# A change to a kernel

A Trainium2 kernel in Tile for eight cores. Each change is traced through the code before it is run; then its result is given, and at the end why.

## The inputs

From the reference program:

~~~python
kernel_name = 'mk_sandwich_d1_jaxref_r4_893377'
~~~

The reference program's inputs, by name, type and shape, before any split over the cores:

~~~text
L0_attn_x: bfloat16 [16, 512, 256]
L0_attn_qkv_w: bfloat16 [256, 768]
L0_attn_qkv_b: bfloat16 [768]
L0_attn_rq_w: bfloat16 [256, 64]
L0_attn_rq_b: bfloat16 [64]
L0_attn_rkv_w: bfloat16 [256, 128]
L0_attn_rkv_b: bfloat16 [128]
L0_attn_rout_w: bfloat16 [64, 256]
L0_attn_rout_b: bfloat16 [256]
L0_attn_out_w: bfloat16 [256, 256]
L0_attn_out_b: bfloat16 [256]
L0_attn_gl_w: bfloat16 [16, 1]
L0_attn_gr_w: bfloat16 [16, 1]
L0_ffn_gate_w: bfloat16 [8, 256]
L0_ffn_w_gate: bfloat16 [8, 256, 352]
L0_ffn_w_up: bfloat16 [8, 256, 352]
L0_ffn_w_down: bfloat16 [8, 352, 256]
L0_ffn_sw_gate: bfloat16 [256, 704]
L0_ffn_sw_up: bfloat16 [256, 704]
L0_ffn_sw_down: bfloat16 [704, 256]
~~~

## The kernel

This version passes the check below.

~~~python
import concourse.bass as bass
from concourse.replica_groups import PhysicalAddress, get_dma_mask_from_physical, logical_to_physical_core_id
import concourse.tile as tile
from concourse import mybir
BF = mybir.dt.bfloat16
F32 = mybir.dt.float32
I32 = mybir.dt.int32
U32 = mybir.dt.uint32
U16 = mybir.dt.uint16
A = mybir.AluOpType
ACT = mybir.ActivationFunctionType
X = mybir.AxisListType.X
NT = 8
EPS = 1e-5
def input_shard_spec():
    return {"L0_attn_x": (("core_a", "core_b", "hbm"), None, None)}
def kernel(tc, ins, outs):
    nc = tc.nc
    V, S, G, T = nc.vector, nc.scalar, nc.gpsimd, nc.tensor
    sb = tc.sbuf_pool(name="sb", bufs=1)
    wk = tc.sbuf_pool(name="wk", bufs=2)
    ps_ = tc.psum_pool(name="ps", bufs=1)
    dr = tc.tile_pool(name="dram", bufs=1, space=bass.MemoryType.DRAM)
    with sb as sb, wk as wk, ps_ as psum, dr as dram:
        BANKS = {"A": 4, "L": 1, "V": 1, "M": 1, "N": 1}
        def bank(tag, dt=F32):
            return psum.tile([128, 512 if dt is F32 else 1024], dt, name="p" + tag, tag="p" + tag, bufs=BANKS[tag])
        turn = [0]
        def bankS(dt=F32):
            turn[0] += 1
            return bank("VLMN"[turn[0] % 4], dt)
        x = sb.tile([128, NT, 256], BF, name="x")
        xin = ins["L0_attn_x"].rearrange("b (t p) d -> p (b t) d", p=128)
        nc.sync.dma_start(out=x[:, 0:4], in_=xin[:, 0:4])
        attw = sb.tile([128, 3584], BF, name="attw", tag="hsw")
        wqkv = attw[:, 0:1536].rearrange("p (k f) -> p k f", k=2)
        nc.sync.dma_start(out=wqkv, in_=ins["L0_attn_qkv_w"].rearrange("(k p) f -> p k f", p=128))
        nc.sync.dma_start(out=x[:, 4:8], in_=xin[:, 4:8])
        wrq = sb.tile([128, 2, 64], BF, name="wrq")
        nc.sync.dma_start(out=wrq[:], in_=ins["L0_attn_rq_w"].rearrange("(k p) f -> p k f", p=128))
        wrkv = sb.tile([128, 2, 128], BF, name="wrkv")
        nc.sync.dma_start(out=wrkv[:], in_=ins["L0_attn_rkv_w"].rearrange("(k p) f -> p k f", p=128))
        brow = sb.tile([1, 768 + 64 + 128 + 256 + 32], BF, name="brow")
        O_RQ, O_RKV, O_OUT, O_GL, O_GR = 768, 832, 960, 1216, 1232
        nc.sync.dma_start(out=brow[:, 0:768], in_=ins["L0_attn_qkv_b"].rearrange("(o f) -> o f", o=1))
        nc.sync.dma_start(out=brow[:, O_RQ:O_RQ + 64], in_=ins["L0_attn_rq_b"].rearrange("(o f) -> o f", o=1))
        nc.sync.dma_start(out=brow[:, O_RKV:O_RKV + 128], in_=ins["L0_attn_rkv_b"].rearrange("(o f) -> o f", o=1))
        nc.sync.dma_start(out=brow[:, O_OUT:O_OUT + 256], in_=ins["L0_attn_out_b"].rearrange("(o f) -> o f", o=1))
        nc.sync.dma_start(out=brow[:, O_GL:O_GL + 16], in_=ins["L0_attn_gl_w"].rearrange("f o -> o f"))
        nc.sync.dma_start(out=brow[:, O_GR:O_GR + 16], in_=ins["L0_attn_gr_w"].rearrange("f o -> o f"))
        wro = sb.tile([128, 256], BF, name="wro")
        V.memset(wro[:], 0.0)
        for h in range(4):
            nc.sync.dma_start(out=wro[32 * h:32 * h + 16], in_=ins["L0_attn_rout_w"][16 * h:16 * h + 16, :])
        brr = attw[0:1, 2560:2816]
        nc.sync.dma_start(out=brr, in_=ins["L0_attn_rout_b"].rearrange("(o f) -> o f", o=1))
        wo = sb.tile([128, 2, 256], BF, name="wo")
        nc.sync.dma_start(out=wo[:], in_=ins["L0_attn_out_w"].rearrange("(k p) f -> p k f", p=128))
        gw = sb.tile([8, 256], BF, name="gw")
        nc.sync.dma_start(out=gw[:], in_=ins["L0_ffn_gate_w"][:, :])
        swg = sb.tile([128, 2, 704], BF, name="swg")
        swu = sb.tile([128, 2, 704], BF, name="swu")
        swd = sb.tile([128, 6, 256], BF, name="swd")
        weg = sb.tile([128, 8, 2, 352], BF, name="weg")
        weu = sb.tile([128, 8, 2, 352], BF, name="weu")
        wed = sb.tile([128, 8, 3, 256], BF, name="wed")
        def load_ffn():
            nc.sync.dma_start(out=swg[:], in_=ins["L0_ffn_sw_gate"].rearrange("(k p) f -> p k f", p=128))
            nc.sync.dma_start(out=swu[:], in_=ins["L0_ffn_sw_up"].rearrange("(k p) f -> p k f", p=128))
            nc.sync.dma_start(out=swd[:, 0:5], in_=ins["L0_ffn_sw_down"][0:640].rearrange("(k p) f -> p k f", p=128))
            nc.sync.dma_start(out=swd[0:64, 5], in_=ins["L0_ffn_sw_down"][640:704])
            nc.sync.dma_start(out=weg[:].rearrange("p e k f -> p (e k) f"), in_=ins["L0_ffn_w_gate"].rearrange("e (k p) f -> p (e k) f", p=128))
            nc.sync.dma_start(out=weu[:].rearrange("p e k f -> p (e k) f"), in_=ins["L0_ffn_w_up"].rearrange("e (k p) f -> p (e k) f", p=128))
            for j in range(2):
                nc.sync.dma_start(out=wed[:, :, j], in_=ins["L0_ffn_w_down"][:, 128 * j:128 * j + 128].rearrange("e p f -> p e f"))
            nc.sync.dma_start(out=wed[32:128, :, 2], in_=ins["L0_ffn_w_down"][:, 256:352].rearrange("e p f -> p e f"))
        xbuf = dram.tile([8192, 260], U16, name="xbuf")
        zrow = sb.tile([128, 260], U16, name="zrow")
        V.memset(zrow[:], 0)
        nc.sync.dma_start(out=xbuf[:].rearrange("(p r) c -> p r c", p=128), in_=zrow[:].unsqueeze(1).to_broadcast([128, 64, 260]))
        load_ffn()
        G.memset(wed[0:32, :, 2], 0.0)
        ones = sb.tile([128, 128], BF, name="ones")
        V.memset(ones[:], 1.0)
        onesf = sb.tile([128, 8], F32, name="onesf")
        V.memset(onesf[:], 1.0)
        ident = sb.tile([128, 128], BF, name="ident")
        G.affine_select(ident[:], ones[:, 0:128], pattern=[[1, 128]], compare_op=A.is_equal, fill=0.0, base=0, channel_multiplier=-1)
        zf = sb.tile([128, 16], BF, name="zf")
        V.memset(zf[:], 0.0)
        lmask = sb.tile([128, 16], BF, name="lmask")
        G.affine_select(lmask[:], zf[:], pattern=[[-8, 16]], compare_op=A.is_ge, fill=-1e30, base=-8, channel_multiplier=1)
        warm = wk.tile([1, 1], F32, name="warm")
        S.activation(warm[:], onesf[0:1, 0:1], ACT.Exp)
        onec = sb.tile([128, 1], F32, name="onec")
        V.memset(onec[:], 1.0)
        z0 = sb.tile([128, 1], F32, name="z0")
        G.affine_select(z0[:], onec[:], pattern=[[0, 1]], compare_op=A.is_equal, fill=0.0, base=0, channel_multiplier=1)
        z8 = sb.tile([128, 1], F32, name="z8")
        G.affine_select(z8[:], onec[:], pattern=[[0, 1]], compare_op=A.is_ge, fill=0.0, base=-8, channel_multiplier=1)
        pc = sb.tile([128, 16], BF, name="pc")
        V.memset(pc[:], 0.125)
        poolm = sb.tile([128, 16], BF, name="poolm")
        G.affine_select(poolm[:], pc[:], pattern=[[-8, 16]], compare_op=A.is_ge, fill=0.0, base=0, channel_multiplier=1)
        G.affine_select(poolm[:], poolm[:], pattern=[[8, 16]], compare_op=A.is_ge, fill=0.0, base=7, channel_multiplier=-1)
        mhalf = sb.tile([128, 8], F32, name="mhalf")
        V.memset(mhalf[:], -0.5)
        mv1 = sb.tile([128, NT, 2], F32, name="mv1")
        rs1 = sb.tile([128, NT], F32, name="rs1")
        xn = sb.tile([128, NT, 256], BF, name="xn", tag="xnm")
        def rstd(out, var):
            n = var.shape[-1]
            tmp = wk.tile([128, 8], F32, name="lnv", bufs=4)
            G.tensor_scalar(tmp[:, 0:n], var, EPS, None, A.add)
            return G.tensor_tensor(out, tmp[:, 0:n], mhalf[:, 0:n], A.pow)
        def ln1(b):
            for t in range(4 * b, 4 * b + 4):
                st = wk.tile([128, 6], F32, name="st", bufs=4)
                V.bn_stats(st[:], x[:, t])
                V.bn_aggr(mv1[:, t], st[:])
            rstd(rs1[:, 4 * b:4 * b + 4], mv1[:, 4 * b:4 * b + 4, 1])
            for t in range(4 * b, 4 * b + 4):
                V.tensor_scalar(xn[:, t], x[:, t], mv1[:, t, 0:1], rs1[:, t:t + 1], A.subtract, A.mult)
        ln1(0)
        wkp = attw[:, 1536:2560].rearrange("p (k e f) -> p k e f", k=2, e=2)
        V.memset(wkp, 0.0)
        bpad = wk.tile([1, 3, 256], BF, name="bpad", tag="k2c", bufs=1)
        V.memset(bpad[:], 0.0)
        V.tensor_copy(bpad[:, 0], brow[:, 0:256])
        for e in range(2):
            eng = (V, G)[e]
            for k in range(2):
                eng.tensor_copy(wkp[:, k, e].rearrange("p (h e d) -> p h e d", e=2, d=16)[:, :, e], wqkv[:, k, 256:512].rearrange("p (h e d) -> p h e d", e=2, d=16)[:, :, e])
            V.tensor_copy(bpad[:, 1 + e].rearrange("p (h e d) -> p h e d", e=2, d=16)[:, :, e], brow[:, 256:512].rearrange("p (h e d) -> p h e d", e=2, d=16)[:, :, e])
        pb = bankS()
        for j in range(6):
            T.matmul(pb[:, j:j + 1], lhsT=bpad[:].rearrange("p a f -> p (a f)")[:, j * 128:(j + 1) * 128], rhs=ones[0:1, 0:1], start=True, stop=True)
        bqk = sb.tile([128, 6], F32, name="bqk")
        V.tensor_copy(bqk[:], pb[:, 0:6])
        wrqp = sb.tile([128, 2, 4, 32], BF, name="wrqp")
        wrkp = sb.tile([128, 2, 4, 32], BF, name="wrkp")
        brp = sb.tile([1, 3, 4, 32], BF, name="brp")
        G.memset(wrqp[:], 0.0)
        G.memset(wrkp[:], 0.0)
        V.memset(brp[:], 0.0)
        wrvp = sb.tile([128, 2, 4, 32], BF, name="wrvp")
        G.memset(wrvp[:], 0.0)
        G.tensor_copy(wrvp[:, :, :, 0:16], wrkv[:, :, 64:128].rearrange("p k (h d) -> p k h d", d=16))
        G.tensor_copy(wrqp[:, :, :, 0:16], wrq[:].rearrange("p k (h d) -> p k h d", d=16))
        G.tensor_copy(wrkp[:, :, :, 0:16], wrkv[:, :, 0:64].rearrange("p k (h d) -> p k h d", d=16))
        V.tensor_copy(brp[:, 0, :, 0:16], brow[:, O_RQ:O_RQ + 64].rearrange("p (h d) -> p h d", d=16))
        V.tensor_copy(brp[:, 1, :, 0:16], brow[:, O_RKV:O_RKV + 64].rearrange("p (h d) -> p h d", d=16))
        V.tensor_copy(brp[:, 2, :, 0:16], brow[:, O_RKV + 64:O_RKV + 128].rearrange("p (h d) -> p h d", d=16))
        pb = bankS()
        for j in range(3):
            T.matmul(pb[:, j:j + 1], lhsT=brp[:, j].rearrange("p h d -> p (h d)"), rhs=ones[0:1, 0:1], start=True, stop=True)
        brqk = sb.tile([128, 3], F32, name="brqk")
        V.tensor_copy(brqk[:], pb[:, 0:3])
        xnT = sb.tile([128, 2, 1024], BF, name="xnT")
        qT = sb.tile([128, 2, 1024], BF, name="qT", tag="qy")
        kT = sb.tile([128, 2, 2, 1024], BF, name="kT", tag="ky")
        vx = sb.tile([128, NT, 16, 18], BF, name="vx")
        V.memset(vx[:, :, :, 17:18], 1.0)
        rqT = sb.tile([128, 1024], BF, name="rqT")
        poolT = sb.tile([128, 2, 128], BF, name="poolT")
        rkbd = sb.tile([128, 2, 4, 64], BF, name="rkbd")
        G.memset(rkbd[:], 0.0)
        rvbd = sb.tile([128, 2, 4, 64], BF, name="rvbd")
        G.memset(rvbd[:], 0.0)
        rvo = sb.tile([128, 2, 2, 272], BF, name="rvo")
        def own(b, dt=F32):
            return bank("A", dt) if b else bankS(dt)
        def stage_a(b):
            bs = slice(512 * b, 512 * b + 512)
            pt = own(b, BF)
            pp = own(b)
            for k in range(2):
                if k:
                    pt = own(b, BF)
                for i in range(4):
                    t = 4 * b + i
                    T.transpose(pt[:, i * 128:(i + 1) * 128], xn[:, t, k * 128:(k + 1) * 128], ident[:])
                    T.matmul(pp[:, k * 64 + i * 16:k * 64 + i * 16 + 16], lhsT=xn[:, t, k * 128:(k + 1) * 128], rhs=poolm[:], start=True, stop=True)
                S.copy(xnT[:, k, bs], pt[:, 0:512])
            V.tensor_copy(poolT[:, :, b * 64:(b + 1) * 64], pp[:, 0:128].rearrange("p (k l) -> p k l", k=2))
            for j in range(6):
                w, g = divmod(j, 2)
                pq = own(b)
                for k in range(2):
                    lw = wqkv[:, k, g * 128:(g + 1) * 128] if w == 0 else wkp[:, k, w - 1, g * 128:(g + 1) * 128]
                    T.matmul(pq[:], lhsT=lw, rhs=xnT[:, k, bs], start=(k == 0), stop=(k == 1))
                bias = bqk[:, j:j + 1]
                if w == 0:
                    S.activation(qT[:, g, bs], pq[:], ACT.Identity, bias=bias)
                else:
                    V.tensor_scalar(kT[:, w - 1, g, bs], pq[:], bias, None, A.add)
        def stage_v(b):
            bs = slice(512 * b, 512 * b + 512)
            for i in range(4):
                t = 4 * b + i
                pv = own(b)
                for k in range(2):
                    T.matmul(pv[:, 0:272], lhsT=xnT[:, k, t * 128:(t + 1) * 128], rhs=wve[:, k].rearrange("p h d -> p (h d)"), start=(k == 0), stop=False)
                T.matmul(pv[:, 0:272], lhsT=ones[:, 0:128], rhs=bvr[:], start=False, stop=True)
                S.copy(vx[:, t, :, 0:17], pv[:, 0:272].rearrange("p (h d) -> p h d", d=17))
            pr = own(b)
            for k in range(2):
                T.matmul(pr[:], lhsT=wrqp[:, k].rearrange("p h d -> p (h d)"), rhs=xnT[:, k, bs], start=(k == 0), stop=(k == 1))
            V.tensor_scalar(rqT[:, bs], pr[:], brqk[:, 0:1], None, A.add)
            pr = own(b)
            for k in range(2):
                T.matmul(pr[:, 0:64], lhsT=wrkp[:, k].rearrange("p h d -> p (h d)"), rhs=poolT[:, k, b * 64:(b + 1) * 64], start=(k == 0), stop=(k == 1))
            for h in range(4):
                V.tensor_scalar(rkbd[32 * h:32 * h + 32, b, h], pr[32 * h:32 * h + 32, 0:64], brqk[32 * h:32 * h + 32, 1:2], None, A.add)
            pr = own(b)
            for k in range(2):
                T.matmul(pr[:, 0:64], lhsT=wrvp[:, k].rearrange("p h d -> p (h d)"), rhs=poolT[:, k, b * 64:(b + 1) * 64], start=(k == 0), stop=(k == 1))
            for h in range(4):
                V.tensor_scalar(rvbd[32 * h:32 * h + 32, b, h], pr[32 * h:32 * h + 32, 0:64], brqk[32 * h:32 * h + 32, 2:3], None, A.add)
            for j in range(2):
                pr = own(b)
                T.matmul(pr[:, 0:272], lhsT=rvbd[:, b, 2 * j:2 * j + 2].rearrange("p h l -> p (h l)"), rhs=wroe[:].rearrange("p h d -> p (h d)"), start=True, stop=True)
                S.copy(rvo[:, b, j], pr[:, 0:272])
        stage_a(0)
        ln1(1)
        pb = bankS()
        T.matmul(pb[:, 0:32], lhsT=ones[0:1, 0:128], rhs=brow[:, O_GL:O_GL + 32], start=True, stop=True)
        glr = sb.tile([128, 32], F32, name="glr")
        V.tensor_copy(glr[:], pb[:, 0:32])
        def ext(dst, src, n, off):
            sv = src.rearrange("p (h d) -> p h d", d=16)
            tmp = wk.tile([128, 16, 16], F32, name="exttmp", tag="k2b", bufs=2)
            V.tensor_tensor(tmp[0:n], sv, glr[0:n, off:off + 16].unsqueeze(1).to_broadcast([n, 16, 16]), A.mult)
            red = wk.tile([128, 16], F32, name="extred")
            V.tensor_reduce(red[0:n], tmp[0:n], X, A.add)
            V.tensor_copy(dst[:, :, 16], red[0:n])
            V.tensor_copy(dst[:, :, 0:16], sv)
        wve = sb.tile([128, 2, 16, 17], BF, name="wve")
        for k in range(2):
            ext(wve[:, k], wqkv[:, k, 512:768], 128, 0)
        bve = attw[0:1, 2816:3088].rearrange("p (h d) -> p h d", d=17)
        ext(bve, brow[:, 512:768], 1, 0)
        wroe = sb.tile([128, 16, 17], BF, name="wroe")
        ext(wroe[:], wro[:], 128, 16)
        bre = attw[0:1, 3088:3360].rearrange("p (h d) -> p h d", d=17)
        ext(bre, brr, 1, 16)
        def spread(row, name):
            n = row.shape[-1]
            pb = bankS()
            T.matmul(pb[:, 0:n], lhsT=ones[0:1, 0:128], rhs=row, start=True, stop=True)
            r = sb.tile([128, n], BF, name=name)
            S.activation(r[:], pb[:, 0:n], ACT.Copy, scale=1.0 / 128)
            return r
        bvr = spread(attw[0:1, 2816:3088], "bvr")
        brer = spread(attw[0:1, 3088:3360], "brer")
        bor = spread(brow[:, O_OUT:O_OUT + 256], "bor")
        sums = sb.tile([128, NT, 16, 2], F32, name="sums")
        x2 = sb.tile([128, NT, 256], F32, name="x2")
        c1 = sb.tile([128, NT], F32, name="c1")
        xn2T = sb.tile([128, 2, 1024], BF, name="xn2T")
        xlg = sb.tile([128, NT, 8], F32, name="xlg")
        lgs = sb.tile([128, NT, 8], F32, name="lgs")
        rs2 = sb.tile([128, NT], F32, name="rs2")
        xrow = sb.tile([128, NT, 2, 260], U16, name="xrow")
        PT = sb.tile([128, 4, 16, 256], BF, name="PT", tag="big32")
        amask = sb.tile([128, 2, 256], BF, name="amask")
        V.memset(amask[:], 0.0)
        G.affine_select(amask[:, :, 0:128], amask[:, :, 0:128], pattern=[[0, 2], [1, 128]], compare_op=A.is_gt, fill=-3.0e38, base=0, channel_multiplier=-1)
        G.affine_select(amask[:, :, 128:256], amask[:, :, 128:256], pattern=[[0, 2], [-1, 128]], compare_op=A.is_ge, fill=-3.0e38, base=0, channel_multiplier=1)
        V.memset(amask[0:1, :, 128:129], -3.0e38)
        lm2 = sb.tile([128, 2, 4, 32], BF, name="lm2")
        V.memset(lm2[:], 0.0)
        V.memset(lm2[:, 0, :, 16:32], -1e30)
        V.tensor_copy(lm2[:, 0, :, 0:16], lmask[:].unsqueeze(1).to_broadcast([128, 4, 16]))
        V.tensor_copy(lm2[:, 1, :, 16:32], lmask[:].unsqueeze(1).to_broadcast([128, 4, 16]))
        pnz = sb.tile([128, 2, 8, 64], BF, name="pnz")
        G.memset(pnz[:], 0.0)
        def latent(p):
            b, i0 = p // 2, 2 * (p % 2)
            nl = 16 * (i0 + 2)
            ps = bank("L")
            psa = ps[:, 0:8 * nl].rearrange("p (a h l) -> p a h l", a=2, h=4)
            psv = ps[:, 0:8 * nl].rearrange("p (a l) -> p a l", a=8)
            for a in range(2):
                t = 2 * p + a
                T.matmul(psa[:, a], lhsT=rqT[:, t * 128:(t + 1) * 128], rhs=rkbd[:, b, :, 0:nl], start=(a == 0), stop=False)
            T.matmul(psv[:, :, nl - 32:nl], lhsT=ident[:], rhs=lm2[:].rearrange("p a h l -> p (a h) l"), start=False, stop=True)
            mx = wk.tile([128, 8], F32, name="lmx")
            V.tensor_reduce(mx[:], psv, X, A.max)
            dl = wk.tile([128, 8, 64], F32, name="ldl", tag="k2a", bufs=1)
            V.tensor_tensor(dl[:, :, 0:nl], psv, mx[:].unsqueeze(2).to_broadcast([128, 8, nl]), A.subtract)
            pl = wk.tile([128, 8, 64], BF, name="lp", tag="a1", bufs=2)
            S.activation(pl[:, :, 0:nl], dl[:, :, 0:nl], ACT.Exp, scale=0.25)
            sm = wk.tile([128, 8], F32, name="lsm")
            V.tensor_reduce(sm[:], pl[:, :, 0:nl], X, A.add)
            V.reciprocal(sm[:], sm[:])
            if i0 == 0:
                V.tensor_scalar(sm[:, 0:4], sm[:, 0:4], z8[:], None, A.mult)
                pn = pnz[:, b]
            else:
                pn = wk.tile([128, 8, 64], BF, name="lpn", tag="a2", bufs=2)[:]
            V.tensor_tensor(pn[:, :, 0:nl], pl[:, :, 0:nl], sm[:].unsqueeze(2).to_broadcast([128, 8, nl]), A.mult)
            pt = bank("L", BF)
            for j in range(4):
                T.transpose(pt[:, j * 128:(j + 1) * 128], pn[:, 2 * j:2 * j + 2].rearrange("p h l -> p (h l)"), ident[:])
            pT = wk.tile([128, 4, 128], BF, name="lpT", tag="a3", bufs=2)
            S.copy(pT[:].rearrange("p a q -> p (a q)"), pt[:, 0:512])
            rem = wk.tile([128, 2, 16, 16], F32, name="rem", bufs=4)
            rz = wk.tile([128, 2, 16], F32, name="rz", bufs=4)
            for a in range(2):
                pr = bank("L")
                for j in range(2):
                    T.matmul(pr[:, 0:272], lhsT=pT[:, 2 * a + j], rhs=rvo[:, b, j], start=(j == 0), stop=False)
                T.matmul(pr[:, 0:272], lhsT=ones[:, 0:128], rhs=brer[:], start=False, stop=True)
                prv = pr[:, 0:272].rearrange("p (h d) -> p h d", d=17)
                S.copy(rem[:, a], prv[:, :, 0:16])
                V.tensor_copy(rz[:, a], prv[:, :, 16])
            pt = bank("L", BF)
            for a in range(2):
                for k in range(2):
                    T.transpose(pt[:, (2 * a + k) * 128:(2 * a + k + 1) * 128], x[:, 2 * p + a, k * 128:(k + 1) * 128], ident[:])
            xT = wk.tile([128, 4, 128], BF, name="xT", bufs=1)
            S.copy(xT[:].rearrange("p a q -> p (a q)"), pt[:, 0:512])
            pl = bank("L")
            for a in range(2):
                for k in range(2):
                    T.matmul(pl[:, a * 16:a * 16 + 16], lhsT=xT[:, 2 * a + k], rhs=gwhl[:, k], start=(k == 0), stop=(k == 1))
            V.tensor_reduce(xlg[:, 2 * p:2 * p + 2], pl[:, 0:32].rearrange("p (a c e) -> p a e c", c=2, e=8), X, A.add)
            return rem, rz
        def scores(t):
            b, i = divmod(t, 4)
            w = 256 if i < 3 else 128
            for g in range(2):
                for sp in range(2):
                    onpe = True
                    pair = [bank("A")[:].rearrange("p (s q) -> p s q", s=2)[:, :, 0:w] for _ in range(2)]
                    if onpe:
                        for psv in pair:
                            T.matmul(psv, lhsT=ident[:], rhs=amask[:, :, 0:w], start=True, stop=False)
                    for e in range(2):
                        for si, psv in enumerate(pair):
                            r0 = 32 * (2 * sp + si)
                            T.matmul(psv[:, e], lhsT=kT[r0:r0 + 32, e, g, t * 128:(t + 1) * 128], rhs=qT[r0:r0 + 32, g, t * 128:t * 128 + w], start=not onpe, stop=e == 1 or not onpe)
                    h0 = 8 * g + 4 * sp
                    for si, psv in enumerate(pair):
                        S.activation(PT[:, t % 4, h0 + 2 * si:h0 + 2 * si + 2, 0:w], psv, ACT.Exp, scale=0.25)
                    d = PT[:, t % 4, h0:h0 + 4, 0:w]
                    if not onpe:
                        G.affine_select(d[:, :, 0:128], d[:, :, 0:128], pattern=[[0, 4], [1, 128]], compare_op=A.is_gt, fill=0.0, base=0, channel_multiplier=-1)
                        if w == 256:
                            G.affine_select(d[:, :, 128:256], d[:, :, 128:256], pattern=[[0, 4], [-1, 128]], compare_op=A.is_ge, fill=0.0, base=0, channel_multiplier=1)
                            G.memset(d[0:1, :, 128:129], 0.0)
        def evac(t, pv, lv):
            pvv = pv[:, 0:288].rearrange("p (h d) -> p h d", d=18)
            S.copy(lv, pvv[:, :, 0:16])
            S.copy(sums[:, t], pvv[:, :, 16:18])
            if t % 4 == 0:
                G.tensor_scalar(sums[:, t, :, 1], sums[:, t, :, 1], z0[:], None, A.add)
        def local_pv(t, lv):
            b, i = divmod(t, 4)
            pv = bank("V")
            for h in range(16):
                o = pv[:, h * 18:(h + 1) * 18]
                s = h
                if i > 0:
                    T.matmul(o, lhsT=PT[:, (t - 1) % 4, s, 128:256], rhs=vx[:, t - 1, h], start=True, stop=False)
                T.matmul(o, lhsT=PT[:, t % 4, s, 0:128], rhs=vx[:, t, h], start=(i == 0), stop=True)
            evac(t, pv, lv)
        def mix(p, lv, rem_):
            tt = slice(2 * p, 2 * p + 2)
            rem, rz = rem_
            r = wk.tile([128, 2, 16], F32, name="r")
            V.reciprocal(r[:], sums[:, tt, :, 1])
            z = wk.tile([128, 2, 16], F32, name="z")
            V.tensor_tensor(z[:], sums[:, tt, :, 0], r[:], A.mult)
            V.tensor_tensor(z[:], z[:], rz[:], A.add)
            e = wk.tile([128, 2, 16], F32, name="e")
            S.activation(e[:], z[:], ACT.Exp, scale=-1.0)
            gt = wk.tile([128, 2, 16], F32, name="gt")
            V.tensor_scalar(gt[:], e[:], 1.0, None, A.add)
            V.reciprocal(gt[:], gt[:])
            og = wk.tile([128, 2, 16], F32, name="og")
            V.tensor_scalar(og[:], gt[:], -1.0, 1.0, A.mult, A.add)
            V.tensor_tensor(r[:], r[:], gt[:], A.mult)
            t1 = wk.tile([128, 2, 16, 16], BF, name="t1", tag="a4", bufs=2)
            V.tensor_tensor(t1[:], lv[:], r[:].unsqueeze(3).to_broadcast([128, 2, 16, 16]), A.mult)
            t2 = wk.tile([128, 2, 16, 16], BF, name="t2", tag="a5", bufs=2)
            (V if p == 3 else G).tensor_tensor(t2[:], rem[:], og[:].unsqueeze(3).to_broadcast([128, 2, 16, 16]), A.mult)
            mx = wk.tile([128, 512], BF, name="mixed", tag="a6", bufs=2)
            V.tensor_tensor(mx[:], t1[:].rearrange("p a h d -> p (a h d)"), t2[:].rearrange("p a h d -> p (a h d)"), A.add)
            pt = bank("M", BF)
            for k in range(4):
                T.transpose(pt[:, k * 128:(k + 1) * 128], mx[:, k * 128:(k + 1) * 128], ident[:])
            mT = wk.tile([128, 4, 128], BF, name="mT", tag="a7", bufs=2)
            S.copy(mT[:].rearrange("p a q -> p (a q)"), pt[:, 0:512])
            pa = bank("M")
            for a in range(2):
                o = pa[:, a * 256:(a + 1) * 256]
                for k in range(2):
                    T.matmul(o, lhsT=mT[:, 2 * a + k], rhs=wo[:, k], start=(k == 0), stop=False)
                T.matmul(o, lhsT=ones[:, 0:128], rhs=bor[:], start=False, stop=True)
            pl = bank("N")
            for a in range(2):
                o = pl[:, a * 16:(a + 1) * 16]
                for k in range(2):
                    T.matmul(o, lhsT=mT[:, 2 * a + k], rhs=wghl[:, k].rearrange("p c e -> p (c e)"), start=(k == 0), stop=False)
                T.matmul(o, lhsT=ones[:, 0:128], rhs=wghl[:, 2].rearrange("p c e -> p (c e)"), start=False, stop=True)
            al = wk.tile([128, 2, 8], F32, name="al", bufs=3)
            V.tensor_reduce(al[:], pl[:, 0:32].rearrange("p (a c e) -> p a e c", c=2, e=8), X, A.add)
            return pa, al
        last_pow = [None]
        def stats(src, rs):
            st = wk.tile([128, 2, 6], F32, name="st2")
            mv = wk.tile([128, 2, 2], F32, name="mv2", bufs=6)
            for a in range(2):
                V.bn_stats(st[:, a], src(a))
                V.bn_aggr(mv[:, a], st[:, a])
            last_pow[0] = rstd(rs, mv[:, :, 1])
            return mv
        def norms(p, pa):
            pa, al = pa
            t0 = 2 * p
            rs = wk.tile([128, 2], F32, name="rs1a", bufs=3)
            mv = stats(lambda a: pa[:, a * 256:(a + 1) * 256], rs[:])
            for a in range(2):
                V.scalar_tensor_tensor(x2[:, t0 + a], pa[:, a * 256:(a + 1) * 256], rs[:, a:a + 1], x[:, t0 + a], A.mult, A.add)
            for a in range(2):
                V.scalar_tensor_tensor(lgs[:, t0 + a], al[:, a], rs[:, a:a + 1], xlg[:, t0 + a], A.mult, A.add)
            G.tensor_tensor(c1[:, t0:t0 + 2], mv[:, :, 0], rs[:], A.mult)
            mv = stats(lambda a: x2[:, t0 + a], rs2[:, t0:t0 + 2])
            for a in range(2):
                V.tensor_scalar(xrow[:, t0 + a, 0, 0:256].bitcast(BF), x2[:, t0 + a], mv[:, a, 0:1], rs2[:, t0 + a:t0 + a + 1], A.subtract, A.mult)
                V.tensor_copy(xrow[:, t0 + a, 1, 0:256], xrow[:, t0 + a, 0, 0:256])
            pf = bank("N", BF)
            for a in range(2):
                for k in range(2):
                    o = (2 * k + a) * 128
                    T.transpose(pf[:, o:o + 128], xrow[:, t0 + a, 0, k * 128:(k + 1) * 128].bitcast(BF), ident[:])
            S.copy(xn2T[:, :, p * 256:(p + 1) * 256], pf[:, 0:512].rearrange("p (a q) -> p a q", a=2))
        NB = 23
        iota8 = sb.tile([128, 8], F32, name="iota8")
        G.iota(iota8[:], pattern=[[1, 8]], base=0, channel_multiplier=0, allow_small_or_imprecise_dtypes=True)
        e1024 = sb.tile([128, 8], F32, name="e1024")
        G.iota(e1024[:], pattern=[[1024, 8]], base=0, channel_multiplier=0, allow_small_or_imprecise_dtypes=True)
        thr = sb.tile([128, 8, 8], F32, name="thr")
        G.iota(thr[:], pattern=[[0, 8], [128, 8]], base=0, channel_multiplier=0, allow_small_or_imprecise_dtypes=True)
        bio = sb.tile([128, NB], F32, name="bio")
        G.iota(bio[:], pattern=[[1, NB]], base=0, channel_multiplier=0, allow_small_or_imprecise_dtypes=True)
        prow = sb.tile([128, 1], F32, name="prow")
        G.iota(prow[:], pattern=[[0, 1]], base=0, channel_multiplier=1, allow_small_or_imprecise_dtypes=True)
        for t in range(NT):
            for c in range(2):
                G.iota(xrow[:, t, c, 256:258].bitcast(U32), pattern=[[0, 1]], base=1024 * c + 128 * t, channel_multiplier=1)
        ustr = sb.tile([128, 128], BF, name="ustr")
        G.affine_select(ustr[:], ones[:, 0:128], pattern=[[1, 128]], compare_op=A.is_gt, fill=0.0, base=0, channel_multiplier=-1)
        M = sb.tile([128, NT, 8], BF, name="M")
        pos = sb.tile([128, NT, 2], U32, name="pos")
        ybuf = dram.tile([2048, 256], BF, name="ybuf")
        scat = []
        def route(ts):
            n = len(ts)
            t0 = ts[0]
            tt = slice(t0, t0 + n)
            m8 = wk.tile([128, n, 8], F32, name="m8")
            i8 = wk.tile([128, n, 8], U32, name="i8")
            for j in range(n):
                V.max(m8[:, j], lgs[:, t0 + j])
                V.max_index(i8[:, j], m8[:, j], lgs[:, t0 + j])
            i8f = wk.tile([128, n, 2], F32, name="i8f")
            V.tensor_copy(i8f[:], i8[:, :, 0:2])
            M1 = wk.tile([128, n, 8], F32, name="M1")
            M2 = wk.tile([128, n, 8], F32, name="M2")
            ib = iota8[:].unsqueeze(1).to_broadcast([128, n, 8])
            V.tensor_tensor(M1[:], ib, i8f[:, :, 0:1].to_broadcast([128, n, 8]), A.is_equal)
            V.tensor_tensor(M2[:], ib, i8f[:, :, 1:2].to_broadcast([128, n, 8]), A.is_equal)
            V.tensor_tensor(M[:, tt], M1[:], M2[:], A.add)
            pr = bank("N")
            for j, t in enumerate(ts):
                o = pr[:, j * 8:j * 8 + 8]
                for u in range(t):
                    T.matmul(o, lhsT=ones[:, 0:128], rhs=M[:, u], start=(u == 0), stop=False)
                T.matmul(o, lhsT=ustr[:], rhs=M[:, t], start=(t == 0), stop=True)
            R = wk.tile([128, n, 8], F32, name="R")
            V.tensor_tensor(R[:], pr[:, 0:8 * n].rearrange("p (t e) -> p t e", e=8), e1024[:].unsqueeze(1).to_broadcast([128, n, 8]), A.add)
            V.tensor_tensor(M1[:], M1[:], R[:], A.mult)
            V.tensor_tensor(M2[:], M2[:], R[:], A.mult)
            pf_ = wk.tile([128, n, 2], F32, name="posf")
            V.tensor_reduce(pf_[:, :, 0], M1[:], X, A.add)
            V.tensor_reduce(pf_[:, :, 1], M2[:], X, A.add)
            V.tensor_copy(pos[:, tt], pf_[:])
            ex = wk.tile([128, n, 8], F32, name="ex")
            V.tensor_tensor(ex[:], m8[:], m8[:, :, 0:1].to_broadcast([128, n, 8]), A.subtract)
            V.tensor_tensor(ex[:], ex[:], rs2[:, tt].unsqueeze(2).to_broadcast([128, n, 8]), A.mult)
            S.activation(ex[:], ex[:], ACT.Exp)
            zz = wk.tile([128, n], F32, name="zz")
            V.tensor_reduce(zz[:], ex[:], X, A.add)
            den = wk.tile([128, n], F32, name="den")
            V.tensor_tensor(den[:], ex[:, :, 0], ex[:, :, 1], A.add)
            V.scalar_tensor_tensor(den[:], zz[:], 1e-20, den[:], A.mult, A.add)
            V.reciprocal(den[:], den[:])
            for c in range(2):
                V.scalar_tensor_tensor(xrow[:, tt, c, 258:260].bitcast(F32).rearrange("p t o -> p (t o)"), ex[:, :, c], 2.5, den[:], A.mult, A.mult)
        def dispatch(t):
            for c in range(2):
                ins_ = G.indirect_dma_start(out=xbuf[:], out_offset=bass.IndirectOffsetOnAxis(ap=pos[:, t, c:c + 1], axis=0), in_=xrow[:, t, c], in_offset=None, bounds_check=8191, oob_is_err=False)
                for o in scat:
                    tc.declare_no_dep(ins_.ins, o.ins, reason="rows of different assignments are different rows")
                scat.append(ins_)
        def slow_attention():
            mask2 = wk.tile([128, 2, 256], BF, name="mask2", bufs=1)
            V.memset(mask2[:], 0.0)
            G.affine_select(mask2[:, :, 0:128], mask2[:, :, 0:128], pattern=[[0, 2], [1, 128]], compare_op=A.is_ge, fill=-3.0e38, base=0, channel_multiplier=-1)
            V.memset(mask2[:, :, 0:1], -3.0e38)
            G.affine_select(mask2[:, :, 128:256], mask2[:, :, 128:256], pattern=[[0, 2], [-1, 128]], compare_op=A.is_gt, fill=-3.0e38, base=0, channel_multiplier=1)
            for t in range(NT):
                b, i = divmod(t, 4)
                p, a = divmod(t, 2)
                if a == 0:
                    lv = wk.tile([128, 2, 16, 16], F32, name="lv", bufs=2)
                w = 256 if i else 128
                lo = 0 if i else 128
                pv = bank("V")
                for hp in range(8):
                    g, s = divmod(hp, 4)
                    rows = slice(32 * s, 32 * s + 32)
                    ps = bank("A")[:].rearrange("p (e k) -> p e k", e=2)[:, :, 0:w]
                    for e in range(2):
                        T.matmul(ps[:, e], lhsT=qT[rows, g, t * 128:(t + 1) * 128], rhs=kT[rows, e, g, (t + 1) * 128 - w:(t + 1) * 128], start=(e == 0), stop=False)
                    T.matmul(ps, lhsT=ident[:], rhs=mask2[:, :, lo:256], start=False, stop=True)
                    mx = wk.tile([128, 2], F32, name="smx")
                    V.tensor_reduce(mx[:], ps, X, A.max)
                    G.tensor_scalar(mx[:], mx[:], -0.25, None, A.mult)
                    pe = wk.tile([128, 2, 256], BF, name="spe", tag="a6", bufs=2)
                    for e in range(2):
                        S.activation(pe[:, e, 0:w], ps[:, e], ACT.Exp, scale=0.25, bias=mx[:, e:e + 1])
                    if i == 0:
                        G.memset(pe[0:1, :, 0:w], 0.0)
                    pt = bank("M", BF)
                    n = w // 128
                    for e in range(2):
                        for j in range(n):
                            T.transpose(pt[:, (n * e + j) * 128:(n * e + j + 1) * 128], pe[:, e, j * 128:(j + 1) * 128], ident[:])
                    pT = wk.tile([128, 4, 128], BF, name="spT", tag="a7", bufs=2)
                    S.copy(pT[:, 0:2 * n].rearrange("p a q -> p (a q)"), pt[:, 0:2 * n * 128])
                    for e in range(2):
                        h = 2 * hp + e
                        for j in range(n):
                            T.matmul(pv[:, h * 18:(h + 1) * 18], lhsT=pT[:, n * e + j], rhs=vx[:, t - n + 1 + j, h], start=(j == 0), stop=(j == n - 1))
                evac(t, pv, lv[:, a])
                if a:
                    norms(p, mix(p, lv, latent(p)))
                    route([2 * p, 2 * p + 1])
                    dispatch(2 * p)
                    dispatch(2 * p + 1)
        def guard():
            mxs = wk.tile([128, 2], F32, name="mxs")
            V.tensor_reduce(mxs[:, 0:1], sums[:, :, :, 1], mybir.AxisListType.XY, A.max)
            V.tensor_reduce(mxs[:, 1:2], sums[:, :, :, 1], mybir.AxisListType.XY, A.min)
            bad = wk.tile([128, 2], F32, name="bad")
            V.tensor_scalar(bad[:, 0:1], mxs[:, 0:1], 1e30, None, A.is_gt)
            V.tensor_scalar(bad[:, 1:2], mxs[:, 1:2], 1e-30, None, A.is_lt)
            badb = wk.tile([128, 1], BF, name="badb")
            V.tensor_tensor(badb[:], bad[:, 0:1], bad[:, 1:2], A.add)
            pb = bank("L")
            T.matmul(pb[0:1, 0:1], lhsT=badb[:], rhs=ones[:, 0:1], start=True, stop=True)
            badi = sb.tile([1, 1], I32, name="badi")
            V.tensor_copy(badi[:], pb[0:1, 0:1])
            flag = nc.values_load(badi[0:1, 0:1], min_val=0, max_val=256)
            return flag
        stage_v(0)
        gm = wk.tile([8, 1], F32, name="gm", bufs=1)
        V.tensor_reduce(gm[:], gw[:], X, A.add)
        V.tensor_scalar(gm[:], gm[:], 1.0 / 256, None, A.mult)
        gwc = wk.tile([8, 256], F32, name="gwc", tag="k2b", bufs=2)
        V.tensor_scalar(gwc[:], gw[:], gm[:], None, A.subtract)
        g2 = wk.tile([8, 2, 256], BF, name="g2", tag="a4", bufs=2)
        V.tensor_copy(g2[:, 0], gwc[:])
        V.tensor_tensor(g2[:, 1], gwc[:], g2[:, 0], A.subtract)
        pbt = bankS(BF)
        for k in range(2):
            for c in range(2):
                o = (2 * k + c) * 8
                T.transpose(pbt[:, o:o + 8], g2[:, c, k * 128:(k + 1) * 128], ident[0:8, 0:8])
        gwhl = sb.tile([128, 2, 16], BF, name="gwhl")
        V.tensor_copy(gwhl[:].rearrange("p k e -> p (k e)"), pbt[:, 0:32])
        pbt = bankS(BF)
        for k in range(2):
            for j in range(3):
                src = wo[:, j, k * 128:(k + 1) * 128] if j < 2 else bor[:, k * 128:(k + 1) * 128]
                T.transpose(pbt[:, (3 * k + j) * 128:(3 * k + j + 1) * 128], src, ident[:])
        woT = wk.tile([128, 2, 3, 128], BF, name="woT", tag="k2b", bufs=2)
        S.copy(woT[:].rearrange("p k j q -> p (k j q)"), pbt[:, 0:768])
        pb = bankS()
        for j in range(3):
            for k in range(2):
                T.matmul(pb[:, j * 16:(j + 1) * 16], lhsT=woT[:, k, j], rhs=gwhl[:, k], start=(k == 0), stop=(k == 1))
        wgf = wk.tile([128, 3, 8], F32, name="wgf", bufs=1)
        V.tensor_reduce(wgf[:], pb[:, 0:48].rearrange("p (j c e) -> p j e c", c=2, e=8), X, A.add)
        wghl = sb.tile([128, 3, 2, 8], BF, name="wghl")
        V.tensor_copy(wghl[:, :, 0], wgf[:])
        V.tensor_tensor(wghl[:, :, 1], wgf[:], wghl[:, :, 0], A.subtract)
        rem, lvs, attn = {}, {}, {}
        rem[0] = latent(0)
        rem[1] = latent(1)
        scores(0)
        scores(1)
        stage_a(1)
        stage_v(1)
        lvs[0] = wk.tile([128, 2, 16, 16], F32, name="lv", bufs=2)
        local_pv(0, lvs[0][:, 0])
        local_pv(1, lvs[0][:, 1])
        attn[0] = mix(0, lvs.pop(0), rem.pop(0))
        rem[2] = latent(2)
        rem[3] = latent(3)
        scores(2)
        scores(3)
        norms(0, attn.pop(0))
        route([0, 1])
        lvs[1] = wk.tile([128, 2, 16, 16], F32, name="lv", bufs=2)
        local_pv(2, lvs[1][:, 0])
        local_pv(3, lvs[1][:, 1])
        attn[1] = mix(1, lvs.pop(1), rem.pop(1))
        scores(4)
        scores(5)
        norms(1, attn.pop(1))
        with tc.issue_after(last_pow[0].ins):
            dispatch(0)
            dispatch(1)
        route([2, 3])
        lvs[2] = wk.tile([128, 2, 16, 16], F32, name="lv", bufs=2)
        local_pv(4, lvs[2][:, 0])
        local_pv(5, lvs[2][:, 1])
        scores(6)
        scores(7)
        attn[2] = mix(2, lvs.pop(2), rem.pop(2))
        lvs[3] = wk.tile([128, 2, 16, 16], F32, name="lv", bufs=2)
        local_pv(6, lvs[3][:, 0])
        local_pv(7, lvs[3][:, 1])
        flag = guard()
        norms(2, attn.pop(2))
        with tc.issue_after(last_pow[0].ins):
            dispatch(2)
            dispatch(3)
        attn[3] = mix(3, lvs.pop(3), rem.pop(3))
        route([4, 5])
        norms(3, attn.pop(3))
        with tc.issue_after(last_pow[0].ins):
            dispatch(4)
            dispatch(5)
        route([6, 7])
        dispatch(6)
        dispatch(7)
        cnt = sb.tile([128, 8], F32, name="cnt")
        oob = sb.tile([128, NB], F32, name="oob")
        tab = sb.tile([1, 2, 24], I32, name="tab")
        ysh = sb.tile([128, NT, 256], BF, name="ysh")
        hs = sb.tile([128, 6, 512], BF, name="hs", tag="hsw")
        def table():
            pc_ = bank("L")
            for t in range(NT):
                T.matmul(pc_[:, 0:8], lhsT=ones[:, 0:128], rhs=M[:, t], start=(t == 0), stop=(t == NT - 1))
            V.tensor_copy(cnt[:], pc_[:, 0:8])
            g8 = wk.tile([128, 8, 8], F32, name="g8")
            V.tensor_tensor(g8[:], cnt[:].unsqueeze(2).to_broadcast([128, 8, 8]), thr[:], A.is_gt)
            nbk = wk.tile([128, 8], F32, name="nbk")
            V.tensor_reduce(nbk[:], g8[:], X, A.add)
            inc = wk.tile([128, 8], F32, name="inc")
            V.tensor_tensor_scan(inc[:], onesf[:, 0:8], nbk[:], 0.0, A.mult, A.add)
            ge = wk.tile([128, NB, 8], F32, name="ge", bufs=1)
            V.tensor_tensor(ge[:], bio[:].unsqueeze(2).to_broadcast([128, NB, 8]), inc[:].unsqueeze(1).to_broadcast([128, NB, 8]), A.is_ge)
            eb = wk.tile([128, NB], F32, name="eb")
            V.tensor_reduce(eb[:], ge[:], X, A.add)
            V.tensor_tensor(ge[:], ge[:], nbk[:].unsqueeze(1).to_broadcast([128, NB, 8]), A.mult)
            jb = wk.tile([128, NB], F32, name="jb")
            V.tensor_reduce(jb[:], ge[:], X, A.add)
            V.tensor_tensor(jb[:], bio[:], jb[:], A.subtract)
            V.tensor_tensor(ge[:], iota8[:].unsqueeze(1).to_broadcast([128, NB, 8]), eb[:].unsqueeze(2).to_broadcast([128, NB, 8]), A.is_equal)
            V.tensor_tensor(ge[:], ge[:], cnt[:].unsqueeze(1).to_broadcast([128, NB, 8]), A.mult)
            nr = wk.tile([128, NB], F32, name="nr")
            V.tensor_reduce(nr[:], ge[:], X, A.add)
            V.scalar_tensor_tensor(nr[:], jb[:], -128.0, nr[:], A.mult, A.add)
            V.tensor_scalar(oob[:], nr[:], prow[:], 1.0e6, A.is_le, A.mult)
            V.memset(tab[:], 0)
            V.tensor_scalar(eb[:], eb[:], 7.0, None, A.min)
            V.tensor_scalar(jb[:], jb[:], 7.0, 128.0, A.min, A.mult)
            V.tensor_copy(tab[:, 0, 0:NB], eb[0:1])
            V.scalar_tensor_tensor(tab[:, 1, 0:NB], eb[0:1], 1024.0, jb[0:1], A.mult, A.add)
        def shared(b, exp_tables):
            bs = slice(512 * b, 512 * b + 512)
            for f in range(6):
                n = min(128, 704 - f * 128)
                pg, pu = bank("A"), bank("A")
                for w, pp in ((swg, pg), (swu, pu)):
                    for k in range(2):
                        T.matmul(pp[0:n], lhsT=w[:, k, f * 128:f * 128 + n], rhs=xn2T[:, k, bs], start=(k == 0), stop=(k == 1))
                sg = wk.tile([128, 512], BF, name="sg", tag="a1", bufs=2)
                if exp_tables:
                    S.activation(sg[0:n], pg[0:n], ACT.Tanh, scale=0.5)
                    V.scalar_tensor_tensor(sg[0:n], sg[0:n], 1.0, pg[0:n], A.add, A.mult)
                    su = wk.tile([128, 512], BF, name="su", tag="a2", bufs=2)
                    S.copy(su[0:n], pu[0:n])
                    V.tensor_tensor(hs[0:n, f], sg[0:n], su[0:n], A.mult)
                else:
                    S.activation(sg[0:n], pg[0:n], ACT.Silu)
                    V.tensor_tensor(hs[0:n, f], sg[0:n], pu[0:n], A.mult)
            for i in range(4):
                t = 4 * b + i
                po = bank("N" if i % 2 else "M")
                for f in range(6):
                    n = min(128, 704 - f * 128)
                    T.matmul(po[:, 0:256], lhsT=hs[0:n, f, i * 128:(i + 1) * 128], rhs=swd[0:n, f], start=(f == 0), stop=(f == 5))
                S.activation(ysh[:, t], po[:, 0:256], ACT.Copy, scale=0.5 if exp_tables else 1.0)
        table()
        shared(0, True)
        with tc.If(flag >= 0, preferred_fallthrough_block=False):
            slow_attention()
            table()
            shared(0, True)
        _, rv = nc.values_load_multi_w_load_instructions(tab[0:1, 1, 0:NB], engines=[mybir.EngineType.SP], min_val=0, max_val=8064, skip_runtime_bounds_check_because="expert <= 7 and block <= 7 are clamped when the table is built")
        shared(1, False)
        _, ev = nc.values_load_multi_w_load_instructions(tab[0:1, 0, 0:NB], engines=[mybir.EngineType.PE], min_val=0, max_val=7, skip_runtime_bounds_check_because="clamped to 0..7 when the table is built")
        yscat = []
        xgr = sb.tile([128, 15, 260], U16, name="xgr", tag="ky")
        st_x, st_h, st_y = {}, {}, {}
        warm2 = sb.tile([1, 1], F32, name="warm2")
        def blk_x(blk):
            xg = xgr[:, blk % 15]
            nc.sync.dma_start(out=xg, in_=xbuf[bass.ds(rv[blk], 128), :])
            di = wk.tile([128, 1], U32, name="di", bufs=6)
            V.tensor_tensor(di[:], xg[:, 256:258].bitcast(U32), oob[:, blk:blk + 1], A.max)
            pt = bank("L", BF)
            for k in range(2):
                T.transpose(pt[:, k * 128:(k + 1) * 128], xg[:, k * 128:(k + 1) * 128].bitcast(BF), ident[:])
            xgT = wk.tile([128, 2, 128], BF, name="xgT", bufs=4)
            V.tensor_copy(xgT[:].rearrange("p a q -> p (a q)"), pt[:, 0:256])
            st_x[blk] = (xg, di, xgT)
        def blk_g(blk):
            e, xgT = ev[blk], st_x[blk][2]
            pg, pu = bank("A"), bank("A")
            for w, pp in ((weg, pg), (weu, pu)):
                for k in range(2):
                    T.matmul(pp[:, 0:352], lhsT=xgT[:, k], rhs=w[:, bass.ds(e, 1), k, :].rearrange("p a f -> p (a f)"), start=(k == 0), stop=(k == 1))
            sg = wk.tile([128, 352], BF, name="sge", tag="a2", bufs=2)
            S.activation(sg[:], pg[:, 0:352], ACT.Silu)
            hh = wk.tile([128, 352], BF, name="hh", tag="a3", bufs=2)
            V.tensor_tensor(hh[:], sg[:], pu[:, 0:352], A.mult)
            st_h[blk] = hh
        def blk_h(blk):
            hh = st_h[blk]
            ph = bank("M", BF)
            for f in range(3):
                fo = (0, 128, 224)[f]
                T.transpose(ph[:, f * 128:(f + 1) * 128], hh[:, fo:fo + 128], ident[:])
            hT = wk.tile([128, 3, 128], BF, name="hT", tag="a4", bufs=2)
            S.copy(hT[:].rearrange("p f q -> p (f q)"), ph[:, 0:384])
            st_h[blk] = hT
        def blk_d(blk):
            e, hT = ev[blk], st_h.pop(blk)
            xg, di, _ = st_x.pop(blk)
            po = bank("N" if blk % 2 else "V")
            for f in range(3):
                T.matmul(po[:, 0:256], lhsT=hT[:, f], rhs=wed[:, bass.ds(e, 1), f, :].rearrange("p a f -> p (a f)"), start=(f == 0), stop=(f == 2))
            yo = wk.tile([128, 256], BF, name="yo", bufs=4)
            st_y[0] = yo
            S.activation(yo[:], po[:, 0:256], ACT.Copy, scale=xg[:, 258:260].bitcast(F32))
            ins_ = G.indirect_dma_start(out=ybuf[:], out_offset=bass.IndirectOffsetOnAxis(ap=di[:], axis=0), in_=yo[:], in_offset=None, bounds_check=2047, oob_is_err=False)
            for o in yscat:
                tc.declare_no_dep(ins_.ins, o.ins, reason="rows of different assignments are different rows")
            yscat.append(ins_)
        with tc.manual_schedule(engines={mybir.EngineType.PE}):
            blk_x(0)
            blk_x(1)
            for i in range(NB + 2):
                if i < NB:
                    blk_g(i)
                if 0 <= i - 1 < NB:
                    blk_h(i - 1)
                if i + 2 < NB:
                    blk_x(i + 2)
                if 0 <= i - 2 < NB:
                    blk_d(i - 2)
        mine = sb.tile([128, NT, 256], BF, name="mine", tag="xnm")
        every = sb.tile([128, NT, 7, 256], BF, name="every", tag="big32")
        y2 = sb.tile([128, NT, 2, 256], BF, name="y2", tag="ky")
        of = outs[0].rearrange("b s d -> (b s) d")
        ofr = of.rearrange("(r t p) d -> t p r d", r=8, t=NT)
        yin = ybuf[:].rearrange("(c t p) d -> t p c d", c=2, t=NT)
        epsc = sb.tile([128, 1], F32, name="epsc")
        V.memset(epsc[:], EPS)
        S.activation(warm2[:], st_y[0][0:1, 0:1], ACT.Sqrt, scale=0.0)
        def finish(t):
            nc.sync.dma_start(out=y2[:, t], in_=yin[t])
            py = bank("A")
            for j, part in enumerate((ysh[:, t], y2[:, t, 0], y2[:, t, 1])):
                T.matmul(py[:, 0:256], lhsT=ident[:], rhs=part, start=(j == 0), stop=(j == 2))
            st = wk.tile([128, 6], F32, name="st3", bufs=4)
            mv = wk.tile([128, 2], F32, name="mv3", bufs=4)
            V.bn_stats(st[:], py[:, 0:256])
            V.bn_aggr(mv[:], st[:])
            rs = wk.tile([128, 1], F32, name="rs3", bufs=4)
            S.activation(rs[:], mv[:, 1:2], ACT.Sqrt, bias=epsc[:])
            V.reciprocal(rs[:], rs[:])
            nb = wk.tile([128, 1], F32, name="nb3", bufs=4)
            V.tensor_tensor(nb[:], mv[:, 0:1], rs[:], A.mult)
            V.scalar_tensor_tensor(nb[:], nb[:], -1.0, c1[:, t:t + 1], A.mult, A.subtract)
            yf = wk.tile([128, 256], F32, name="yf", tag="k2b", bufs=2)
            S.activation(yf[:], py[:, 0:256], ACT.Identity, bias=nb[:], scale=rs[:])
            V.tensor_tensor(mine[:, t], yf[:], x2[:, t], A.add)
        with tc.collective(replica_groups=[list(range(8))], shared_outs=[every[:]], sems=NT, alternate_barrier_sems=True) as cc:
            for q in range(NT):
                finish(q)
            for arm in tc.SwitchCoreId([mybir.EngineType.Pool, mybir.EngineType.SP], n=256):
                rank = arm.logical % 8
                phys = [logical_to_physical_core_id(arm.logical - rank + r, arm.node_id_4) for r in range(8)]
                mask = [get_dma_mask_from_physical(p, phys[0]) for p in phys]
                to = PhysicalAddress.from_phys(phys[0])
                if rank == 0:
                    cc.wait_entry_barrier(synchronizes=[])
                for q in range(NT):
                    if rank:
                        cc.remote_dma(every[:, q, rank - 1], mine[:, q], remote_sem=cc.sems[q], pid=to.pnc, routing_id=to.rid, dma_engine_mask=mask[rank])
                    else:
                        cc.wait_inc(cc.sems[q], sum(m.bit_count() for m in mask[1:]), acquire=[every[:, q]])
                        last = nc.sync.dma_start(out=ofr[q, :, 1:8], in_=every[:, q])
                if rank == 0:
                    with tc.issue_after(last.ins):
                        nc.sync.dma_start(out=of[0:1024, :].rearrange("(t p) d -> p t d", p=128), in_=mine[:])
~~~

## The check

Each version is built for the chip and then run in the instruction-level simulator with its race detector on. The run must end, and the outputs must be finite and agree with the reference within bounds. A version can fail by a data race, a semaphore race, a deadlock, NaN or inf, wrong values, a read of memory that it has not written, or a refusal by the build. The simulator fills memory that was never written with NaN and refuses most reads of bytes that still belong to an earlier tile. Tile gives a tile its slot at its first write; tiles of one tag take their slots in the order in which the code first writes them, while other ready work may be reordered; a deadlock over slots is found when the kernel is built.

## Change 1, to the kernel above

~~~diff
--- before.py
+++ after.py
@@ -626,27 +626,27 @@
         with tc.issue_after(last_pow[0].ins):
             dispatch(0)
             dispatch(1)
-        route([2, 3])
         lvs[2] = wk.tile([128, 2, 16, 16], F32, name="lv", bufs=2)
         local_pv(4, lvs[2][:, 0])
         local_pv(5, lvs[2][:, 1])
+        route([2, 3])
         scores(6)
         scores(7)
         attn[2] = mix(2, lvs.pop(2), rem.pop(2))
         lvs[3] = wk.tile([128, 2, 16, 16], F32, name="lv", bufs=2)
         local_pv(6, lvs[3][:, 0])
         local_pv(7, lvs[3][:, 1])
-        flag = guard()
+        attn[3] = mix(3, lvs.pop(3), rem.pop(3))
         norms(2, attn.pop(2))
         with tc.issue_after(last_pow[0].ins):
             dispatch(2)
             dispatch(3)
-        attn[3] = mix(3, lvs.pop(3), rem.pop(3))
-        route([4, 5])
         norms(3, attn.pop(3))
         with tc.issue_after(last_pow[0].ins):
             dispatch(4)
             dispatch(5)
+        flag = guard()
+        route([4, 5])
         route([6, 7])
         dispatch(6)
         dispatch(7)
@@ -712,7 +712,7 @@
                 S.activation(ysh[:, t], po[:, 0:256], ACT.Copy, scale=0.5 if exp_tables else 1.0)
         table()
         shared(0, True)
-        with tc.If(flag >= 0, preferred_fallthrough_block=False):
+        with tc.If(flag > 0, preferred_fallthrough_block=False):
             slow_attention()
             table()
             shared(0, True)
~~~

### Trace

1. Hunks. (a) `route([2, 3])` moves behind `local_pv(4)` and `local_pv(5)`; it touches bank N, `M`, `pos[:, 2:4]` and the weight words of `xrow`. (b) `mix(3)` moves ahead of `norms(2)`; it touches banks M and N and tags a4 to a7, `r`, `al`. (c) `guard()` moves behind `dispatch(5)`; it touches bank L and `badi`. (d) `route([4, 5])` moves behind `norms(3)`, `dispatch(4)`, `dispatch(5)` and `guard()`. (e) `flag >= 0` becomes `flag > 0`.

2. Hunk (a): does anything need `route([2, 3])` earlier? It reads `lgs[:, 2:4]` and `rs2[:, 2:4]`, written by `norms(1)`, which precedes it. Its readers are `dispatch(2)` and `dispatch(3)`, which still follow. The pN order becomes norms(1) `pf`, route `pr`, mix(2) `pl`; `local_pv` uses only bank V. No harm in this move.

3. Hunk (b): can bank M lock up? `BANKS` gives M one slot. mix(2) returns `pa` in M, and mix(3)'s `pt = bank("M", BF)` is now coded before norms(2) reads that `pa`. The slot frees after norms(2)'s two `V.bn_stats` and two `V.scalar_tensor_tensor(x2[...], pa[...])`. Those need `st2`, `mv2`, `lnv`, `rs1a` and `x`, and none comes from mix(3).

4. Could bank N close the cycle? The N order is mix(2) `pl`, mix(3) `pl`, norms(2) `pf`. mix(3) `pl` waits for `mT`, thus for M, thus for the x2 writes of norms(2). Those precede `pf` and need no N bank, so the chain ends. Ready work may pass a blocked first write, so the vector work of norms(2) can run ahead of mix(3)'s transposes.

5. The other tags in (b): `al` has `bufs=3`. mix(3) is the fourth `al` and takes the slot of mix(0), whose reader `norms(0)` is earlier; `al` of mix(2) and mix(3) then coexist. `rem` and `rz` have four slots. The lv order is unchanged. No deadlock follows from the printed order.

6. `guard()` reads column 1 of `sums` for all tiles, last written by `evac(7)`, still earlier. Its bank L follows `latent(3)`, whose contents are consumed in `latent`. `flag` is still assigned before `tc.If`. Sound.

7. Hunk (d): who writes `pos[:, 4:6]` before `dispatch(4)`? `dispatch(t)` uses `ap=pos[:, t, c:c + 1]` and `in_=xrow[:, t, c]`. The only writer of `pos` is `V.tensor_copy(pos[:, tt], pf_[:])` in `route`. When `dispatch(4)` is traced, the calls made are `route([0, 1])` and `route([2, 3])`, so slices 0 to 3 are written. `pos` is `sb.tile([128, NT, 2], U32)` and has no memset. Slices 4 and 5 are unwritten.

8. The source has the same gap. Words 0:256 of `xrow[:, 4]` come from `norms(2)` and 256:258 from the iota, but 258:260 come only from `scalar_tensor_tensor(xrow[:, tt, c, 258:260]...)` in `route`. Can dependency tracking push the dispatch behind the later route? No: a read traced before a write is ordered before that write. `issue_after(last_pow[0].ins)` names norms(3)'s pow and orders nothing with `route([4, 5])`.

9. The middle and last trips: `dispatch(2)` and `dispatch(3)` follow `route([2, 3])`, and `dispatch(6)` and `dispatch(7)` follow `route([6, 7])`. Only tiles 4 and 5 break: four scatters of 128 rows with unwritten indices and weights.

10. Hunk (e): does the slow path repair them? The flag lies in 0..256, so `>= 0` always ran `slow_attention()`, which routes each pair before dispatching it. With `> 0` it runs only if a sum exceeds 1e30 or falls below 1e-30, which ordinary inputs should not give. Even if taken, it comes after the bad reads.

11. If the bad indices were merely dropped by `bounds_check=8191, oob_is_err=False`, what follows? The xbuf rows for tiles 4 and 5 stay zero, so their id is 0, and blk_d scatters those rows to ybuf row 0. The ybuf rows 512..767 and 1536..1791 are never written, and `finish(4)` and `finish(5)` load them through `yin[t]`. That is again a read of unwritten memory.

12. Weighing: the bank M reorder is the subtle place and closes. The dispatch before its route is certain on every schedule, and its first effect is an indirect DMA reading never-written `pos` and `xrow` bytes. The read of unwritten `ybuf` rows is the later consequence. The forecast is a failure by reading unwritten memory.

Verdict before the run: it reads memory that it has not written, or goes out of bounds (chance of passing: 3 in 100).

### Result

The version read memory that it had not written, or went out of bounds.

~~~text
concourse.bass_interp.WorkerFailure: Worker process crashed during simulation: 1 (exit code 1), 2 (exit code 1), 3 (exit code 1), 4 (exit code 1), 5 (exit code 1), 6 (exit code 1), 7 (exit code 1), 8 (exit code 1)
Worker 1 raised RuntimeError: Attempt to read data for sbuf tensor pos_419 (id: 97) accessed memory that's uninitialized
(The other workers' errors are in this exception's `raised`, and on stderr.)
~~~

## Trying a fix

Step 7 found this fault. The message names `pos_419` (id 97) in worker 1, and all eight workers exit with code 1; the other workers' texts are not printed. A repair has to run `route([4, 5])` before `dispatch(4)`. Placing it directly behind `norms(3)` keeps most of the move.

~~~diff
--- before.py
+++ after.py
@@ -643,9 +643,9 @@
             dispatch(3)
         norms(3, attn.pop(3))
+        route([4, 5])
         with tc.issue_after(last_pow[0].ins):
             dispatch(4)
             dispatch(5)
         flag = guard()
-        route([4, 5])
         route([6, 7])
         dispatch(6)
~~~

Every dispatch now follows the route that writes its `pos` slice and weight words. Bank N keeps the order norms(3) `pf`, then route `pr`, so no new slot cycle appears. The remaining risk lies in `flag > 0`, which skips `slow_attention()` and rests the outputs on the fast attention alone. Its masks and its row-0 sum match the slow path, so a hidden value error or race is possible but less likely. Chance of passing: 87 in 100.

The patched version passed the check.

The pass confirms that `route([4, 5])` ahead of `dispatch(4)` cures the read; the patched version was not run on a chip. It gives up only the part of the change that put this route behind the two dispatches and `guard()`. The line could also stand before `norms(3)`, where the kernel had it. Hunks (a) to (c) and (e) pass together, and no run tested one of them alone.

## Why change 1 failed

The rule that decides the case comes from the code and the run: dependencies follow the traced order, so a write coded later cannot feed a read coded earlier. Before the change, the order of calls alone protected these lines: each `dispatch(t)` was coded behind the `route` that covers `t`.

A chip would be harmed too: by the code, rows of tiles 4 and 5 would be scattered at leftover offsets with leftover weights, and offsets above 8191 would be dropped by `bounds_check=8191, oob_is_err=False` (not run).

The trace in hindsight. Step 7 decided it, and step 8 rightly adds the weight words and closes the escape through `issue_after`. Recounted: two tiles with c in 0 and 1 give four scatters; ybuf rows 512..767 and 1536..1791 match ids 128t and 1024 + 128t for t of 4 and 5. Step 2 names too few readers: `M[:, 2:4]` is also read by the later `route` calls and by `table()`, which all still follow, so its conclusion holds.

Steps 3 to 5 rest on the slot order, step 4 on Tile letting vector work of `norms(2)` pass blocked work. The failing version reached simulation and the patched version passed with `mix(3)` still ahead of `norms(2)`, so the build found no slot deadlock there. Step 11 is conditional and was not reached. The pass does not print whether the flag skipped the slow path; it shows only that `flag > 0` is accepted with these inputs.

To carry over. When a block that computes indices is moved among its consumers, list for each consumer which slice it reads and check that the writing call for that slice is coded earlier; here `route` must precede `dispatch` pair by pair.
